# A change to a kernel

A Trainium2 kernel in raw Bass for eight cores. Each change is traced through the code before it is run; then its result is given, and at the end why.

## The inputs

From the reference program:

~~~python
kernel_name = 'mk_seq_preln_d1_jaxref_1024_432f44'
def setup_inputs(seed: int = 0):
    np.random.seed(seed)
    _w = jnp.asarray
    def _L0_attn_setup():
        import jax, jax.numpy as jnp
        import numpy as np
        B, T, D = (4, 4096, 1024)
        def _rmsnorm(y, w):
            return y * jax.lax.rsqrt(jnp.mean(y * y, axis=-1, keepdims=True) + 1e-06) * w
        key = jax.random.key(seed)
        ks = jax.random.split(key, 6)
        std = np.sqrt(2.0 / D).astype(np.float32)
        return {'x': jax.random.normal(ks[0], (B, T, D), dtype=jnp.float32), 'Wr': jax.random.normal(ks[1], (D, D), dtype=jnp.float32) * std, 'Wk': jax.random.normal(ks[2], (D, D), dtype=jnp.float32) * std, 'Wv': jax.random.normal(ks[3], (D, D), dtype=jnp.float32) * std, 'Wo': jax.random.normal(ks[4], (D, D), dtype=jnp.float32) * std, 'decay': jnp.ones((D,), dtype=jnp.float32) * 0.99, 'ln_w': jnp.ones((D,), dtype=jnp.float32)}
    _L0_attn_in = _L0_attn_setup()
    def _L0_ffn_setup():
        import jax, jax.numpy as jnp
        import numpy as np
        ALPHA = 1.0
        key = jax.random.key(seed)
        ks = jax.random.split(key, 7)
        B, S, IN, OUT = (8, 8192, 1024, 1024)
        RANK, DDIM, UDIM = (4, 100, 50)
        return {'hidden_states': jax.random.normal(ks[0], (B, S, IN), dtype=jnp.float32), 'W': jax.random.normal(ks[1], (OUT, IN), dtype=jnp.float32) * 0.02, 'b': jax.random.normal(ks[2], (OUT,), dtype=jnp.float32) * 0.02, 'lora_down': jax.random.normal(ks[3], (RANK, DDIM), dtype=jnp.float32) * 0.1, 'lora_up': jax.random.normal(ks[4], (UDIM, RANK), dtype=jnp.float32) * 0.1, 'down_aux': jax.random.normal(ks[5], (DDIM, IN), dtype=jnp.float32) * 0.03, 'up_aux': jax.random.normal(ks[6], (OUT, UDIM), dtype=jnp.float32) * 0.03}
    _L0_ffn_in = _L0_ffn_setup()
    _d = {
        "L0_attn_x": _L0_attn_in["x"],
        "L0_attn_Wr": _L0_attn_in["Wr"],
        "L0_attn_Wk": _L0_attn_in["Wk"],
        "L0_attn_Wv": _L0_attn_in["Wv"],
        "L0_attn_Wo": _L0_attn_in["Wo"],
        "L0_attn_decay": _L0_attn_in["decay"],
        "L0_attn_ln_w": _L0_attn_in["ln_w"],
        "L0_ffn_W": _L0_ffn_in["W"],
        "L0_ffn_b": _L0_ffn_in["b"],
        "L0_ffn_lora_down": _L0_ffn_in["lora_down"],
        "L0_ffn_lora_up": _L0_ffn_in["lora_up"],
        "L0_ffn_down_aux": _L0_ffn_in["down_aux"],
        "L0_ffn_up_aux": _L0_ffn_in["up_aux"],
    }
    _x0 = _d["L0_attn_x"]
    _d["L0_attn_x"] = jax.random.normal(jax.random.fold_in(jax.random.key(seed), 1), (4, 4096, 1024), dtype=_x0.dtype)
    del _x0
    return _d
~~~

## The kernel

This version passes the check below.

~~~python
import numpy as np
import contextlib
import ml_dtypes
import concourse.bass as bass
import concourse.mybir as mybir
from concourse.bass_utils import run_bass_kernel_spmd
F32 = mybir.dt.float32
BF16 = mybir.dt.bfloat16
AF = mybir.ActivationFunctionType
ALU = mybir.AluOpType
B, T, D = 4, 4096, 1024
HALF = 2048
LN_CAP = 23.025850929940457
NP, NO, NG = 16, 32, 16
def build_nc():
    nc = bass.Bass("TRN2", target_bir_lowering=False)
    def dram(name, shape, kind="ExternalInput"):
        return nc.dram_tensor(name, shape, F32, kind=kind).ap()
    x_own = dram("x_own", [HALF, D])
    x_pre = dram("x_pre", [HALF, D])
    Wk_h = dram("WkT", [8, 128, D])
    Wv_h = dram("WvT", [8, 128, D])
    Wr_h = dram("WrT", [8, 128, D])
    Wo_h = dram("WoT", [8, 128, D])
    Wf_h = dram("WfT", [8, 128, D])
    cst_h = dram("cst", [128, 24])
    b_h = dram("b_row", [1, D])
    ldT_h = dram("ldT", [100, 4])
    luT_h = dram("luT", [4, 50])
    da_h = dram("down_aux", [100, D])
    uaT_h = dram("uaT", [50, D])
    id_h = nc.dram_tensor("ident", [128, 128], BF16, kind="ExternalInput").ap()
    out_h = dram("out", [HALF, D], kind="ExternalOutput")
    with contextlib.ExitStack() as stk:
        def sb(name, shape, dtype):
            return stk.enter_context(nc.sbuf_tensor(name, shape, dtype))
        def sem(name):
            return stk.enter_context(nc.semaphore(name))
        WK = sb("WK", [128, 8192], BF16)
        WV = sb("WV", [128, 8192], BF16)
        WR = sb("WR", [128, 8192], BF16)
        WO = sb("WO", [128, 8192], BF16)
        WF = sb("WF", [128, 8192], BF16)
        lnT = sb("lnT", [128, 4 * 8 * 512], BF16)
        yT = sb("yT", [128, 2 * 8 * 512], BF16)
        ln2T = sb("ln2T", [128, 2 * 8 * 128], BF16)
        lnc = [sb(f"lnc{k}", [128, D], BF16) for k in range(4)]
        XT = [sb(f"XT{k}", [128, D], F32) for k in range(3)]
        X1 = [sb(f"X1_{k}", [128, D], F32) for k in range(3)]
        XR = [sb(f"XR{k}", [128, D], F32) for k in range(2)]
        ET = [sb(f"ET{k}", [128, 1024], F32) for k in range(2)]
        KP = sb("KP", [128, 1024], F32)
        STA = [sb(f"STA{k}", [128, 512], F32) for k in range(2)]
        TH = [sb(f"TH{k}", [128, 512], F32) for k in range(2)]
        iota = sb("iota", [128, 1024], F32)
        bb = sb("bb", [128, D], F32)
        ident = sb("ident_t", [128, 128], BF16)
        junk = sb("junk", [128, 128], F32)
        warm = sb("warm", [128, 512], BF16)
        cst = sb("cst_t", [128, 24], F32)
        e8 = sb("e8", [128, 8], F32)
        dec = sb("dec", [128, 8], F32)
        lnd = sb("lnd", [128, 8], F32)
        nld = sb("nld", [128, 8], F32)
        cE = sb("cE", [128, 8], F32)
        tb = sb("tb", [128, 4], F32)
        bpre = sb("bpre", [128, 16], F32)
        bown = sb("bown", [128, 32], F32)
        acc = sb("acc", [128, 16], F32)
        carry = sb("carry", [128, 8], F32)
        kc_ = sb("kconst", [128, 4], F32)
        bn = sb("bn", [128, 4 * 12], F32)
        mv = sb("mv", [128, 48 * 2], F32)
        ve = sb("ve", [128, 48], F32)
        rs = sb("rs", [128, 48], F32)
        nb = sb("nb", [128, 48], F32)
        ssq = sb("ssq", [128, 16], F32)
        sqe = sb("sqe", [128, 16], F32)
        inv = sb("inv", [128, 16], F32)
        ldT = sb("ldT_t", [100, 4], BF16)
        luT = sb("luT_t", [4, 50], BF16)
        PS = stk.enter_context(nc.psum_tensor("PS", [128, 8 * 512], F32))
        da = yT[0:100, 4096:5120]
        m1 = yT[0:4, 5120:6144]
        uaT = yT[0:50, 6144:7168]
        m2 = yT[0:50, 7168:8192]
        d_cst = sem("d_cst")
        d_x = [sem(f"d_x{k}") for k in range(8)]
        d_wk = [sem(f"d_wk{k}") for k in range(8)]
        d_wv = [sem(f"d_wv{k}") for k in range(8)]
        d_wr = [sem(f"d_wr{k}") for k in range(8)]
        d_wf = [sem(f"d_wf{k}") for k in range(2)]
        d_wo = [sem(f"d_wo{k}") for k in range(2)]
        d_lora = sem("d_lora")
        d_bb = sem("d_bb")
        d_id = sem("d_id")
        d_xr = [sem(f"d_xr{k}") for k in range(4)]
        d_st = [sem(f"d_st{k}") for k in range(5)]
        p_k, p_v, p_r = sem("p_k"), sem("p_v"), sem("p_r")
        p_s, p_o, p_f, p_m = sem("p_s"), sem("p_o"), sem("p_f"), sem("p_m")
        p_t, p_t2 = sem("p_t"), sem("p_t2")
        v_pro = sem("v_pro")
        v_kc = sem("v_kc")
        v_bn, v_mv, v_ve = sem("v_bn"), sem("v_mv"), sem("v_ve")
        v_bn2, v_mv2, v_ve2 = sem("v_bn2"), sem("v_mv2"), sem("v_ve2")
        v_sq = sem("v_sq")
        v_uk, v_uv = sem("v_uk"), sem("v_uv")
        v_car = sem("v_car")
        v_st, v_cc, v_y = sem("v_st"), sem("v_cc"), sem("v_y")
        v_ss, v_x1, v_oa, v_out = sem("v_ss"), sem("v_x1"), sem("v_oa"), sem("v_out")
        v_m = sem("v_m")
        a_pro = sem("a_pro")
        a_e, a_th = sem("a_e"), sem("a_th")
        a_ap, a_ev = sem("a_ap"), sem("a_ev")
        a_ap2, a_ev2 = sem("a_ap2"), sem("a_ev2")
        g_init = sem("g_init")
        g_wo = sem("g_wo")
        g_rs, g_nb, g_rs2, g_nb2 = sem("g_rs"), sem("g_nb"), sem("g_rs2"), sem("g_nb2")
        g_inv = sem("g_inv")
        block = stk.enter_context(nc.Block())
        def bank(k, n=1):
            return PS[:, k * 512:(k + n) * 512]
        def lnT_chunk(c):
            q, r = (c // 4) % 4, c % 4
            v = lnT[:, q * 4096:(q + 1) * 4096].rearrange("p (k t) -> p k t", k=8)
            return v[:, :, r * 128:(r + 1) * 128]
        def ln2T_chunk(g):
            s = g % 2
            return ln2T[:, s * 1024:(s + 1) * 1024].rearrange("p (k t) -> p k t", k=8)
        def y_tile(b, m):
            o = (b % 2) * 4096 + m * 512
            return yT[:, o:o + 512]
        def y_chunk(g, m):
            o = ((g // 4) % 2) * 4096 + m * 512 + (g % 4) * 128
            return yT[:, o:o + 128]
        def x_tile(c):
            if c < 8:
                return (XT + X1 + XR)[c]
            return XT[(c - 8) % 3]
        def x_sem(c):
            if c < 8:
                return d_x[c], 16
            return d_x[(c - 8) % 3], 16 * ((c - 8) // 3 + 2)
        def lnc_of(c):
            return lnc[c % 4] if c < 24 else lnc[c % 2]
        def turn_bank(c):
            k = (1, 5, 3, 7)[c % 4] if c < 8 else 6 + c % 2 if c < 23 else 1
            return bank(k).bitcast(BF16)
        def turns_of(n):
            return {3: (8, 9), 4: (10,), 5: (11,), 6: (12,), 7: (13, 14), 8: (15,),
                    }.get(n, (7 + n,) if n > 8 else ())
        def own_chunk(i):
            if i == 0:
                return 23
            return 24 + i // 2 if i < 16 and i % 2 == 1 else None
        def e_own(i):
            s = i % 4
            return ET[s // 2][:, (s % 2) * 512:(s % 2 + 1) * 512]
        def kp_own(i):
            return KP[:, (i % 2) * 512:(i % 2 + 1) * 512]
        def o_bank(g):
            return 6 if g in (13, 15) else 2
        def f_bank(g):
            return {13: 2, 15: 6}.get(g, 4)
        def sq_place(g):
            return bank(4 if g <= 12 else 0)[:, 0:128]
        def x1_of(g):
            return {14: XT[2], 15: KP}.get(g, X1[g % 3])
        def xr_of(g):
            return XT[g - 14] if g >= 14 else XR[g % 2]
        def xr_sem(g):
            return (d_xr[g - 12], 16) if g >= 14 else (d_xr[g % 2], 16 * (g // 2 + 1))
        def st_sem(g):
            return d_st[g - 11] if g >= 14 else d_st[g % 3]
        wf_stage = (X1[0], X1[1])
        wo_stage = (X1[2], XR[1])
        def sync_program(e):
            def x_load(c):
                src = x_pre if c < 16 else x_own
                r = c % 16
                e.dma_start(out=x_tile(c)[:], in_=src[r * 128:(r + 1) * 128, :]
                            ).then_inc(x_sem(c)[0], 16)
            def x_next(c):
                e.wait_ge(a_ap, c - 3 if c < 11 else c - 2)
                x_load(c)
            def residual(g):
                if g == 1:
                    e.wait_ge(g_wo, 8)
                elif 2 <= g < 14:
                    e.wait_ge(v_x1, g - 1)
                elif g >= 14:
                    e.wait_ge(a_ap, 32)
                e.dma_start(out=xr_of(g)[:], in_=x_own[g * 128:(g + 1) * 128, :]
                            ).then_inc(xr_sem(g)[0], 16)
            def store(g):
                e.wait_ge(v_out, g + 1)
                e.dma_start(out=out_h[g * 128:(g + 1) * 128, :], in_=x1_of(g)[:]
                            ).then_inc(st_sem(g), 16)
            e.dma_start(out=cst[:], in_=cst_h).then_inc(d_cst, 16)
            x_load(0)
            e.dma_start(out=ident[:], in_=id_h).then_inc(d_id, 16)
            x_load(2)
            e.wait_ge(d_x[0], 16)
            x_load(4)
            e.wait_ge(d_x[2], 16)
            x_load(6)
            for c in range(8, 28):
                x_next(c)
            residual(0)
            x_next(28)
            residual(1)
            for c in range(29, 32):
                x_next(c)
            for g in range(12):
                residual(g + 2)
                if g >= 1:
                    store(g - 1)
                if g in (6, 7):
                    residual(g + 8)
            for g in range(11, 15):
                store(g)
            for j in range(2):
                cols = slice(j * 512, (j + 1) * 512)
                e.wait_ge(v_out, 16 + j)
                e.dma_start(out=out_h[15 * 128:16 * 128, cols], in_=x1_of(15)[:, cols]
                            ).then_inc(st_sem(15), 16)
            e.wait_ge(d_st[0], 16 * 5)
            e.wait_ge(d_st[1], 16 * 5)
            e.wait_ge(d_st[2], 16 * 4)
            e.wait_ge(d_st[3], 16)
            e.wait_ge(d_st[4], 32)
        def tensor_program(e):
            def block_ready(q):
                e.wait_ge(a_ev, 4 * q + 4)
            def turn(c):
                e.wait_ge(a_ap, c + 1)
                if c == 0:
                    e.wait_ge(d_id, 16)
                if 4 <= c < 8:
                    e.wait_ge(a_ev, c - 3)
                elif 8 <= c < 23:
                    e.wait_ge(v_uv, 2)
                    e.wait_ge(a_ev, c - 1)
                elif c == 23:
                    e.wait_ge(v_uk, 16)
                else:
                    e.wait_ge(a_ev, c)
                    if c >= 29:
                        e.wait_ge(a_ev2, c - 29)
                for k in range(8):
                    ins = e.transpose(turn_bank(c)[:, k * 128:(k + 1) * 128],
                                      lnc_of(c)[:, k * 128:(k + 1) * 128], ident[:])
                ins.then_inc(p_t, 1)
            def turn_second(g):
                e.wait_ge(a_ap2, g + 1)
                e.wait_ge(a_ev, min(30 + g, 32))
                if g >= 1:
                    e.wait_ge(a_ev2, g)
                src = lnc[2 + g % 2]
                for k in range(8):
                    ins = e.transpose(bank(1).bitcast(BF16)[:, k * 128:(k + 1) * 128],
                                      src[:, k * 128:(k + 1) * 128], ident[:])
                ins.then_inc(p_t2, 1)
            def proj_half(psum, W, m, q, h):
                for kc in range(8):
                    o = (q % 4) * 4096 + kc * 512 + h * 256
                    ins = e.matmul(psum[:, h * 256:(h + 1) * 256],
                                   W[:, m * 1024 + kc * 128:m * 1024 + (kc + 1) * 128],
                                   lnT[:, o:o + 256], start=(kc == 0), stop=(kc == 7))
                return ins
            def proj(psum, W, m, q):
                for kc in range(8):
                    o = (q % 4) * 4096 + kc * 512
                    ins = e.matmul(psum, W[:, m * 1024 + kc * 128:
                                           m * 1024 + (kc + 1) * 128],
                                   lnT[:, o:o + 512], start=(kc == 0), stop=(kc == 7))
                return ins
            def k_bank(n):
                return 2 * (n % 2)
            def v_bank(n):
                return 6 if n == 1 else 4
            e.wait_ge(v_kc, 3)
            for _ in range(24):
                e.matmul(bank(0), warm[:, 0:128], warm[:], start=True, stop=True)
            turn(0)
            turn(1)
            turn(2)
            e.wait_ge(a_ev, 2)
            e.wait_ge(d_wk[0], 16)
            proj_half(bank(0), WK, 0, 0, 0)
            e.wait_ge(d_wv[0], 16)
            proj_half(bank(4), WV, 0, 0, 0)
            turn(3)
            turn(4)
            e.wait_ge(a_ev, 4)
            proj_half(bank(0), WK, 0, 0, 1)
            proj_half(bank(4), WV, 0, 0, 1)
            turn(5)
            e.wait_ge(d_wk[1], 16)
            proj(bank(2), WK, 1, 0)
            turn(6)
            e.wait_ge(d_wv[1], 16)
            proj(bank(6), WV, 1, 0)
            turn(7)
            e.wait_ge(a_ev, 6)
            proj_half(bank(1), WK, 0, 1, 0)
            proj_half(bank(5), WV, 0, 1, 0)
            e.wait_ge(a_ev, 8)
            proj_half(bank(1), WK, 0, 1, 1).then_inc(p_k, 1)
            proj_half(bank(5), WV, 0, 1, 1).then_inc(p_v, 1)
            proj(bank(3), WK, 1, 1).then_inc(p_k, 1)
            proj(bank(7), WV, 1, 1).then_inc(p_v, 1)
            for n in range(2, NP):
                blk, m = n // 8, n % 8
                if n < 8:
                    e.wait_ge(d_wk[m], 16)
                if n == 8:
                    block_ready(2)
                e.wait_ge(v_uk, n - 1)
                proj(bank(k_bank(n)), WK, m, 2 * blk)
                if n == 8:
                    for c in turns_of(n):
                        turn(c)
                    e.wait_ge(v_uv, n)
                    proj(bank(v_bank(n)), WV, m, 2 * blk)
                    block_ready(3)
                proj(bank(k_bank(n) + 1), WK, m, 2 * blk + 1).then_inc(p_k, 1)
                if n < 8:
                    e.wait_ge(d_wv[m], 16)
                if n != 8:
                    for c in turns_of(n):
                        turn(c)
                    e.wait_ge(v_uv, 1 if n == 2 else n)
                    proj(bank(v_bank(n)), WV, m, 2 * blk)
                proj(bank(v_bank(n) + 1), WV, m, 2 * blk + 1).then_inc(p_v, 1)
            def low_rank(k):
                pair = 2 if k % 2 == 0 else 4
                if k == 0:
                    e.wait_ge(v_uk, 16)
                    e.wait_ge(d_lora, 64)
                elif k == 1:
                    e.wait_ge(v_uv, 16)
                    e.wait_ge(v_m, 1)
                elif k == 2:
                    e.wait_ge(v_m, 2)
                else:
                    e.wait_ge(v_m, k - 1)
                for j in range(2):
                    cols = slice(j * 512, (j + 1) * 512)
                    if k == 0:
                        ins = e.matmul(bank(pair + j)[0:4, :], ldT[:], da[:, cols],
                                       start=True, stop=True)
                    elif k == 1:
                        ins = e.matmul(bank(pair + j)[0:50, :], luT[:], m1[:, cols],
                                       start=True, stop=True)
                    else:
                        kc = k - 2
                        ins = e.matmul(bank(pair + j),
                                       m2[:, kc * 128:(kc + 1) * 128],
                                       uaT[:, cols], start=True, stop=True)
                ins.then_inc(p_m, 1)
            def squares(g):
                e.wait_ge(v_y, 8 * (g // 4) + 8)
                if g == 0:
                    e.wait_ge(v_m, 10)
                elif 2 <= g <= 12:
                    e.wait_ge(v_oa, g - 1)
                elif g >= 13:
                    e.wait_ge(a_th, NO)
                    e.wait_ge(v_ss, g)
                for m in range(8):
                    ins = e.matmul(sq_place(g), y_chunk(g, m), y_chunk(g, m),
                                   start=(m == 0), stop=(m == 7))
                ins.then_inc(p_s, 1)
            def out_proj(g):
                if g == 0:
                    e.wait_ge(g_wo, 8)
                    e.wait_ge(v_m, 10)
                elif g == 13:
                    e.wait_ge(v_uv, 16 + NO)
                elif g >= 14:
                    e.wait_ge(v_x1, g - 1)
                else:
                    e.wait_ge(v_x1, g)
                o = o_bank(g)
                for m in range(8):
                    for j in range(2):
                        ins = e.matmul(bank(o + j), y_chunk(g, m),
                                       WO[:, m * 1024 + j * 512:
                                          m * 1024 + (j + 1) * 512],
                                       start=(m == 0), stop=(m == 7))
                ins.then_inc(p_o, 1)
            def ffn(g):
                e.wait_ge(a_ev2, g + 1)
                if g in (13, 15):
                    e.wait_ge(v_x1, g + 1 if g == 15 else 15)
                elif g == 14:
                    e.wait_ge(v_oa, 13)
                elif g >= 1:
                    e.wait_ge(v_oa, g)
                if g <= 11:
                    e.wait_ge(v_ss, g + 2)
                o = f_bank(g)
                def product(m, j):
                    return e.matmul(bank(o + j), ln2T_chunk(g)[:, m, :],
                                    WF[:, m * 1024 + j * 512:m * 1024 + (j + 1) * 512],
                                    start=(m == 0), stop=(m == 7))
                if g < 15:
                    for m in range(8):
                        product(m, 0)
                        ins = product(m, 1)
                    ins.then_inc(p_f, 1)
                else:
                    for j in range(2):
                        for m in range(8):
                            ins = product(m, j)
                        ins.then_inc(p_f, 1)
            for i in range(NO):
                b, m = i // 8, i % 8
                if m == 0:
                    block_ready(4 + b)
                e.wait_ge(v_uk, 16 + i)
                if i == 0:
                    e.wait_ge(a_ev, 23)
                proj(bank(6), WK, m, 4 + b).then_inc(p_k, 1)
                if own_chunk(i) is not None:
                    turn(own_chunk(i))
                if i >= 1:
                    e.wait_ge(v_uv, 16 + i)
                proj(bank(7), WV, m, 4 + b).then_inc(p_v, 1)
                if b == 0:
                    e.wait_ge(d_wr[m], 16)
                if i >= 1:
                    e.wait_ge(a_th, i)
                proj(bank(0), WR, m, 4 + b).then_inc(p_r, 1)
                if b == 0:
                    for k in ((0,), (1,), (2,), (3,), (4,), (5,), (6, 7), (8, 9))[m]:
                        low_rank(k)
                elif m % 2 == 1:
                    g = (b - 1) * 4 + m // 2
                    if g >= 1:
                        turn_second(g - 1)
                    squares(g)
                    out_proj(g)
                    if g >= 1:
                        ffn(g - 1)
            squares(12)
            out_proj(12)
            turn_second(11)
            squares(13)
            out_proj(13)
            ffn(11)
            squares(14)
            out_proj(14)
            turn_second(12)
            squares(15)
            out_proj(15)
            turn_second(13)
            ffn(12)
            turn_second(14)
            ffn(13)
            turn_second(15)
            ffn(14)
            ffn(15)
        def vector_program(e):
            def stats(c):
                s, n = x_sem(c)
                e.wait_ge(s, n)
                o = (c % 4) * 12
                x = x_tile(c)
                if c >= 4:
                    e.wait_ge(v_mv, c - 3)
                e.bn_stats(bn[:, o:o + 6], x[:, 0:512]).then_inc(v_bn, 1)
                e.bn_stats(bn[:, o + 6:o + 12], x[:, 512:1024]).then_inc(v_bn, 1)
                e.wait_ge(v_bn, 2 * c + 2)
                e.bn_aggr(mv[:, 2 * c:2 * c + 2], bn[:, o:o + 12]).then_inc(v_mv, 1)
                e.wait_ge(v_mv, c + 1)
                e.tensor_scalar_add(ve[:, c:c + 1], mv[:, 2 * c + 1:2 * c + 2], 1e-5
                                    ).then_inc(v_ve, 1)
            e.memset(kc_[:, 0:1], LN_CAP).then_inc(v_kc, 1)
            e.memset(kc_[:, 2:3], -0.5).then_inc(v_kc, 1)
            e.memset(warm[:], 0.0).then_inc(v_kc, 1)
            for c in range(5):
                stats(c)
            e.wait_ge(a_pro, 1)
            e.tensor_scalar_add(e8[:], e8[:], 1.0).then_inc(v_pro, 1)
            e.wait_ge(v_pro, 1)
            e.reciprocal(dec[:], e8[:]).then_inc(v_pro, 1)
            e.wait_ge(v_pro, 2)
            e.tensor_scalar_max(dec[:], dec[:], 1e-7).then_inc(v_pro, 1)
            for b in range(4):
                e.tensor_scalar_add(tb[:, b:b + 1], cst[:, 17:18], 512.0 * b
                                    ).then_inc(v_pro, 1)
            for c in range(5, 8):
                stats(c)
            e.wait_ge(a_pro, 2)
            e.tensor_scalar_mul(nld[:], lnd[:], -1.0).then_inc(v_pro, 1)
            e.tensor_scalar_mul(bpre[:, 0:8], lnd[:], 2047.0).then_inc(v_pro, 1)
            e.tensor_scalar_mul(bpre[:, 8:16], lnd[:], 1023.0).then_inc(v_pro, 1)
            e.wait_ge(v_pro, 10)
            for b in range(4):
                e.tensor_scalar(bown[:, 8 * b:8 * b + 8], lnd[:], tb[:, b:b + 1],
                                LN_CAP, ALU.mult, ALU.add).then_inc(v_pro, 1)
            for n in range(NP):
                m = n % 8
                e.wait_ge(p_k, n + 1)
                e.wait_ge(a_e, n + 1)
                if n == 0:
                    e.wait_ge(a_pro, 3)
                if n >= 1:
                    e.wait_ge(v_uv, n)
                e.scalar_tensor_tensor(KP[:], ET[n % 2][:], cE[:, m:m + 1],
                                       bank(2 * (n % 2), 2), ALU.min, ALU.mult
                                       ).then_inc(v_uk, 1)
                stats(8 + n)
                e.wait_ge(p_v, n + 1)
                e.wait_ge(v_uk, n + 1)
                e.scalar_tensor_tensor(KP[:], KP[:], 1.0, bank(6 if n == 1 else 4, 2),
                                       ALU.mult, ALU.mult,
                                       accum_out=acc[:, n:n + 1]).then_inc(v_uv, 1)
            e.wait_ge(v_uv, 16)
            e.tensor_add(carry[:], acc[:, 0:8], acc[:, 8:16]).then_inc(v_car, 1)
            e.wait_ge(v_car, 1)
            e.tensor_scalar(carry[:], carry[:], cst[:, 16:17], None, ALU.mult
                            ).then_inc(v_car, 1)
            def low_rank(k):
                pair = 2 if k % 2 == 0 else 4
                e.wait_ge(p_m, k + 1)
                if k == 0:
                    e.tensor_copy(m1, bank(pair, 2)[0:4, :]).then_inc(v_m, 1)
                elif k == 1:
                    e.tensor_copy(m2, bank(pair, 2)[0:50, :]).then_inc(v_m, 1)
                else:
                    kc = k - 2
                    e.wait_ge(d_wf[kc % 2], 16 * (kc // 2 + 1))
                    e.tensor_tensor(WF[:, kc * 1024:(kc + 1) * 1024],
                                    wf_stage[kc % 2][:], bank(pair, 2), ALU.add
                                    ).then_inc(v_m, 1)
            def gate(i):
                b, m = i // 8, i % 8
                e.wait_ge(a_th, i + 1)
                e.wait_ge(v_st, i + 1)
                if b >= 2:
                    e.wait_ge(p_o, 4 * (b - 1))
                e.scalar_tensor_tensor(y_tile(b, m), TH[i % 2][:], 1.0,
                                       STA[i % 2][:], ALU.add, ALU.mult
                                       ).then_inc(v_y, 1)
                e.tensor_copy(carry[:, m:m + 1], STA[i % 2][:, 511:512]
                              ).then_inc(v_cc, 1)
            def sum_squares(g):
                e.wait_ge(p_s, g + 1)
                if g == 0:
                    e.wait_ge(d_id, 16)
                e.scalar_tensor_tensor(
                    junk[:], sq_place(g), 1.0,
                    ident[:], ALU.mult, ALU.mult,
                    accum_out=ssq[:, g:g + 1]).then_inc(v_ss, 1)
                e.wait_ge(v_ss, g + 1)
                e.tensor_scalar(sqe[:, g:g + 1], ssq[:, g:g + 1], 1.0 / 1024.0, 4e-6,
                                ALU.mult, ALU.add).then_inc(v_sq, 1)
            def residual(g):
                e.wait_ge(p_o, g + 1)
                e.wait_ge(g_inv, g + 1)
                s, n = xr_sem(g)
                e.wait_ge(s, n)
                if 3 <= g < 14:
                    e.wait_ge(d_st[g % 3], 16 * (g // 3))
                x1 = x1_of(g)
                e.scalar_tensor_tensor(x1[:], bank(o_bank(g), 2), inv[:, g:g + 1],
                                       xr_of(g)[:], ALU.mult, ALU.add
                                       ).then_inc(v_x1, 1)
                o = (g % 4) * 12
                e.wait_ge(v_x1, g + 1)
                e.bn_stats(bn[:, o:o + 6], x1[:, 0:512]).then_inc(v_bn2, 1)
                e.bn_stats(bn[:, o + 6:o + 12], x1[:, 512:1024]).then_inc(v_bn2, 1)
                e.wait_ge(v_bn2, 2 * g + 2)
                e.bn_aggr(mv[:, 64 + 2 * g:66 + 2 * g], bn[:, o:o + 12]
                          ).then_inc(v_mv2, 1)
                e.wait_ge(v_mv2, g + 1)
                e.tensor_scalar_add(ve[:, 32 + g:33 + g], mv[:, 65 + 2 * g:66 + 2 * g],
                                    1e-5).then_inc(v_ve2, 1)
            def finish(g):
                x1 = x1_of(g)
                e.wait_ge(p_f, g + 1)
                e.wait_ge(a_ap2, g + 1)
                e.tensor_tensor(x1[:], x1[:], bank(f_bank(g), 2), ALU.add
                                ).then_inc(v_oa, 1)
                e.wait_ge(v_oa, g + 1 if g < 14 else 16)
                if g == 0:
                    e.wait_ge(d_bb, 16)
                e.tensor_tensor(x1[:], x1[:], bb[:], ALU.add).then_inc(v_out, 1)
            def finish_last():
                x1 = x1_of(15)
                e.wait_ge(a_ap2, 16)
                e.tensor_tensor(x1[:], x1[:], bb[:], ALU.add).then_inc(v_oa, 1)
                finish(14)
                for j in range(2):
                    cols = slice(j * 512, (j + 1) * 512)
                    e.wait_ge(p_f, 16 + j)
                    e.tensor_tensor(x1[:, cols], x1[:, cols], bank(f_bank(15) + j),
                                    ALU.add).then_inc(v_out, 1)
            done = 0
            for i in range(NO):
                b, m = i // 8, i % 8
                e.wait_ge(p_k, 16 + i + 1)
                e.wait_ge(a_e, 16 + i + 1)
                e.scalar_tensor_tensor(kp_own(i), e_own(i), 1.0, bank(6),
                                       ALU.min, ALU.mult).then_inc(v_uk, 1)
                if i > done:
                    gate(done)
                    done += 1
                e.wait_ge(p_v, 16 + i + 1)
                e.wait_ge(v_uk, 16 + i + 1)
                e.tensor_tensor(kp_own(i), kp_own(i), bank(7), ALU.mult
                                ).then_inc(v_uv, 1)
                e.wait_ge(v_uv, 16 + i + 1)
                if b == 0:
                    e.wait_ge(v_car, 2)
                else:
                    e.wait_ge(v_cc, i - 7)
                e.tensor_tensor_scan(out=STA[i % 2][:],
                                     data0=dec[:, m:m + 1].to_broadcast([128, 512]),
                                     data1=kp_own(i), initial=carry[:, m:m + 1],
                                     op0=ALU.mult, op1=ALU.add).then_inc(v_st, 1)
                if b == 0:
                    for k in ((0,), (1,), (2,), (3,), (4,), (5,), (6, 7), (8, 9))[m]:
                        low_rank(k)
                if b <= 1 and m % 2 == 0:
                    stats(24 + i // 2)
                if b >= 1 and m % 2 == 1:
                    g = (b - 1) * 4 + m // 2
                    sum_squares(g)
                    gate(done)
                    done += 1
                    residual(g)
                    if g >= 1:
                        finish(g - 1)
            sum_squares(12)
            residual(12)
            sum_squares(13)
            residual(13)
            finish(11)
            sum_squares(14)
            residual(14)
            sum_squares(15)
            residual(15)
            finish(12)
            finish(13)
            finish_last()
        def scalar_program(e):
            def x_load(c):
                e.dma_start(out=x_tile(c)[:], in_=x_pre[c * 128:(c + 1) * 128, :]
                            ).then_inc(x_sem(c)[0], 16)
            def staging_free(c):
                if c >= 4:
                    e.wait_ge(p_t, c - 3 if c < 26 else c - 1)
            def normalise(c):
                e.wait_ge(g_nb, c + 1)
                staging_free(c)
                e.activation(out=lnc_of(c)[:], in_=x_tile(c)[:], func=AF.Identity,
                             bias=nb[:, c:c + 1], scale=rs[:, c:c + 1]
                             ).then_inc(a_ap, 1)
            def evacuate(c):
                e.wait_ge(p_t, c + 1)
                if c >= 16:
                    e.wait_ge(p_v, 8 if c < 24 else 16)
                e.activation(out=lnT_chunk(c),
                             in_=turn_bank(c).rearrange("p (k t) -> p k t", k=8),
                             func=AF.Copy).then_inc(a_ev, 1)
            def decay_prefix(n):
                blk, m = n // 8, n % 8
                if n >= 2:
                    e.wait_ge(v_uk, n - 1)
                e.activation(out=ET[n % 2][:], in_=iota[:], func=AF.Exp,
                             scale=nld[:, m:m + 1],
                             bias=bpre[:, n:n + 1]).then_inc(a_e, 1)
            def decay_own(i):
                m = i % 8
                if i < 4:
                    e.wait_ge(v_uk, 15 + i // 2)
                else:
                    e.wait_ge(v_uk, 16 + i - 3)
                e.activation(out=e_own(i), in_=iota[:, 0:512], func=AF.Exp,
                             scale=lnd[:, m:m + 1],
                             bias=bown[:, i:i + 1]).then_inc(a_e, 1)
            def tanh(i):
                e.wait_ge(p_r, i + 1)
                if i >= 2:
                    e.wait_ge(v_y, i - 1)
                e.activation(out=TH[i % 2][:], in_=bank(0), func=AF.Tanh, scale=0.5
                             ).then_inc(a_th, 1)
            def normalise_second(g):
                e.wait_ge(g_nb2, g + 1)
                if g < 2:
                    e.wait_ge(p_t, 23 + g)
                else:
                    e.wait_ge(p_t2, g - 1)
                k = 32 + g
                e.activation(out=lnc[2 + g % 2][:], in_=x1_of(g)[:],
                             func=AF.Identity, bias=nb[:, k:k + 1],
                             scale=rs[:, k:k + 1]).then_inc(a_ap2, 1)
            def evacuate_second(g):
                e.wait_ge(p_t2, g + 1)
                if g >= 2:
                    e.wait_ge(p_f, g - 1)
                e.activation(out=ln2T_chunk(g),
                             in_=bank(1).bitcast(BF16).rearrange("p (k t) -> p k t", k=8),
                             func=AF.Copy).then_inc(a_ev2, 1)
            x_load(1)
            x_load(3)
            e.wait_ge(v_kc, 1)
            e.activation(out=kc_[:, 1:2], in_=kc_[:, 0:1], func=AF.Exp
                         )
            e.wait_ge(d_x[1], 16)
            x_load(5)
            normalise(0)
            for c in range(1, 8):
                normalise(c)
                if c == 1:
                    x_load(7)
                evacuate(c - 1)
                if c == 2:
                    e.wait_ge(d_cst, 16)
                    e.activation(out=e8[:], in_=cst[:, 0:8], func=AF.Exp, scale=-1.0
                                 ).then_inc(a_pro, 1)
                if c == 5:
                    e.wait_ge(v_pro, 3)
                    e.activation(out=lnd[:], in_=dec[:], func=AF.Ln
                                 ).then_inc(a_pro, 1)
                    e.wait_ge(a_pro, 2)
                    e.activation(out=cE[:], in_=lnd[:], func=AF.Exp, scale=2047.0,
                                 bias=kc_[:, 0:1]).then_inc(a_pro, 1)
            evacuate(7)
            e.wait_ge(g_init, 1)
            e.wait_ge(v_pro, 10)
            decay_prefix(0)
            decay_prefix(1)
            for n in range(NP):
                if n == 8:
                    evacuate(15)
                normalise(8 + n)
                if n + 2 < NP:
                    decay_prefix(n + 2)
                if n != 8:
                    for c in turns_of(n):
                        evacuate(c)
            e.wait_ge(v_pro, 14)
            decay_own(0)
            decay_own(1)
            for i in range(NO):
                b, m = i // 8, i % 8
                if own_chunk(i) is not None:
                    evacuate(own_chunk(i))
                tanh(i)
                if m % 2 == 1 and i >= 11:
                    evacuate_second((b - 1) * 4 + m // 2 - 1)
                if m % 2 == 0 and i >= 10:
                    normalise_second((i - 10) // 2)
                if i + 2 < NO:
                    decay_own(i + 2)
                if b <= 1 and m % 2 == 0:
                    normalise(24 + i // 2)
            normalise_second(11)
            evacuate_second(11)
            normalise_second(12)
            normalise_second(13)
            evacuate_second(12)
            evacuate_second(13)
            normalise_second(14)
            evacuate_second(14)
            normalise_second(15)
            evacuate_second(15)
        def gpsimd_program(e):
            def rsqrt_first(c):
                e.wait_ge(v_ve, c + 1)
                if c == 0:
                    e.wait_ge(v_kc, 2)
                e.tensor_tensor(rs[:, c:c + 1], ve[:, c:c + 1], kc_[:, 2:3], ALU.pow
                                ).then_inc(g_rs, 1)
                e.wait_ge(g_rs, c + 1)
                e.tensor_scalar(nb[:, c:c + 1], mv[:, 2 * c:2 * c + 1],
                                rs[:, c:c + 1], -1.0, ALU.mult, ALU.mult
                                ).then_inc(g_nb, 1)
            def rsqrt_gate(g):
                e.wait_ge(v_sq, g + 1)
                e.tensor_tensor(inv[:, g:g + 1], sqe[:, g:g + 1], kc_[:, 2:3], ALU.pow
                                ).then_inc(g_inv, 1)
            def rsqrt_second(g):
                c = 32 + g
                e.wait_ge(v_ve2, g + 1)
                e.tensor_tensor(rs[:, c:c + 1], ve[:, c:c + 1], kc_[:, 2:3], ALU.pow
                                ).then_inc(g_rs2, 1)
                e.wait_ge(g_rs2, g + 1)
                e.tensor_scalar(nb[:, c:c + 1], mv[:, 2 * c:2 * c + 1],
                                rs[:, c:c + 1], -1.0, ALU.mult, ALU.mult
                                ).then_inc(g_nb2, 1)
            def weights(dst, src, m, s):
                e.dma_start(out=dst[:, m * 1024:(m + 1) * 1024], in_=src[m]
                            ).then_inc(s[m], 16)
            e.wait_ge(d_x[0], 16)
            weights(WK, Wk_h, 0, d_wk)
            weights(WV, Wv_h, 0, d_wv)
            rsqrt_first(0)
            weights(WK, Wk_h, 1, d_wk)
            rsqrt_first(1)
            weights(WV, Wv_h, 1, d_wv)
            rsqrt_first(2)
            e.iota(iota[:], pattern=[[1, 1024]], base=0, channel_multiplier=0,
                   allow_small_or_imprecise_dtypes=True).then_inc(g_init, 1)
            for m in range(2, 7):
                rsqrt_first(m + 1)
                weights(WK, Wk_h, m, d_wk)
                weights(WV, Wv_h, m, d_wv)
            weights(WK, Wk_h, 7, d_wk)
            weights(WV, Wv_h, 7, d_wv)
            def wf_load(kc):
                if kc >= 2:
                    e.wait_ge(v_m, 2 + kc - 1)
                e.dma_start(out=wf_stage[kc % 2][:], in_=Wf_h[kc]
                            ).then_inc(d_wf[kc % 2], 16)
            def wo_load(kc):
                if kc >= 2:
                    e.wait_ge(g_wo, kc - 1)
                e.dma_start(out=wo_stage[kc % 2][:], in_=Wo_h[kc]
                            ).then_inc(d_wo[kc % 2], 16)
            e.dma_start(out=ldT[:], in_=ldT_h).then_inc(d_lora, 16)
            e.dma_start(out=luT[:], in_=luT_h).then_inc(d_lora, 16)
            e.dma_start(out=da, in_=da_h).then_inc(d_lora, 16)
            e.dma_start(out=uaT, in_=uaT_h).then_inc(d_lora, 16)
            e.wait_ge(a_ap, 8)
            for c in range(8, 24):
                rsqrt_first(c)
                if 14 <= c < 22:
                    weights(WR, Wr_h, c - 14, d_wr)
                if 15 <= c < 23:
                    wo_load(c - 15)
                if c >= 16:
                    kc = c - 16
                    e.wait_ge(d_wo[kc % 2], 16 * (kc // 2 + 1))
                    if kc == 0:
                        e.wait_ge(d_cst, 16)
                    e.tensor_scalar(WO[:, kc * 1024:(kc + 1) * 1024],
                                    wo_stage[kc % 2][:], cst[:, 8 + kc:9 + kc], None,
                                    ALU.mult).then_inc(g_wo, 1)
            wf_load(0)
            wf_load(1)
            e.dma_start(out=bb[:], in_=b_h.broadcast_to((128, D))).then_inc(d_bb, 16)
            rsqrt_first(24)
            rsqrt_first(25)
            wf_load(2)
            wf_load(3)
            rsqrt_first(26)
            wf_load(4)
            wf_load(5)
            rsqrt_first(27)
            wf_load(6)
            wf_load(7)
            rsqrt_first(28)
            for g in range(16):
                rsqrt_gate(g)
                rsqrt_second(g)
                if g < 3:
                    rsqrt_first(29 + g)
        block.sync(sync_program)
        block.tensor(tensor_program)
        block.vector(vector_program)
        block.scalar(scalar_program)
        block.gpsimd(gpsimd_program)
    return nc
_nc_cache = None
def kernel(**inputs):
    global _nc_cache
    def arr(name):
        return np.ascontiguousarray(np.asarray(inputs[name], dtype=np.float32))
    def by_feature(w):
        return np.ascontiguousarray(
            w.reshape(8, 128, 8, 128).transpose(0, 3, 2, 1).reshape(8, 128, D))
    def by_row(w):
        return np.ascontiguousarray(w.T.reshape(8, 128, D))
    x = arr("L0_attn_x")
    shared = {
        "WkT": by_feature(arr("L0_attn_Wk")),
        "WvT": by_feature(arr("L0_attn_Wv")),
        "WrT": by_feature(arr("L0_attn_Wr")),
        "WoT": by_row(arr("L0_attn_Wo")),
        "WfT": by_row(arr("L0_ffn_W")),
        "b_row": arr("L0_ffn_b").reshape(1, D),
        "ldT": np.ascontiguousarray(arr("L0_ffn_lora_down").T),
        "luT": np.ascontiguousarray(arr("L0_ffn_lora_up").T),
        "down_aux": arr("L0_ffn_down_aux"),
        "uaT": np.ascontiguousarray(arr("L0_ffn_up_aux").T),
        "ident": np.eye(128, dtype=ml_dtypes.bfloat16),
    }
    decay8 = arr("L0_attn_decay").reshape(8, 128).T
    lnw8 = arr("L0_attn_ln_w").reshape(8, 128).T
    if _nc_cache is None:
        _nc_cache = build_nc()
    nc = _nc_cache
    in_maps = []
    for cid in range(8):
        b, h = cid // 2, cid % 2
        cst = np.zeros((128, 24), np.float32)
        cst[:, 0:8] = decay8
        cst[:, 8:16] = lnw8
        cst[:, 16] = float(h)
        cst[:, 17] = float(h * HALF)
        in_maps.append(dict(
            shared, cst=cst,
            x_own=np.ascontiguousarray(x[b, h * HALF:(h + 1) * HALF]),
            x_pre=np.ascontiguousarray(x[b, 0:HALF])))
    res = run_bass_kernel_spmd(nc, in_maps, core_ids=list(range(8)))
    out = np.empty((B, T, D), np.float32)
    for cid in range(8):
        b, h = cid // 2, cid % 2
        out[b, h * HALF:(h + 1) * HALF] = res.results[cid]["out"]
    return out
~~~

## The check

Each version is built for the chip and then run in the instruction-level simulator with its race detector on. The run must end, and the outputs must be finite and agree with the reference within bounds. A version can fail by a data race, a semaphore race, a deadlock, NaN or inf, wrong values, a read of memory that it has not written, or a refusal by the build. The simulator fills memory that was never written with NaN and refuses most reads of bytes that still belong to an earlier tile.

## Change 1, to the kernel above

~~~diff
--- before.py
+++ after.py
@@ -117,6 +117,7 @@
         g_wo = sem("g_wo")
         g_rs, g_nb, g_rs2, g_nb2 = sem("g_rs"), sem("g_nb"), sem("g_rs2"), sem("g_nb2")
         g_inv = sem("g_inv")
+        g_out = sem("g_out")
         block = stk.enter_context(nc.Block())
         def bank(k, n=1):
             return PS[:, k * 512:(k + n) * 512]
@@ -193,7 +194,10 @@
                 e.dma_start(out=xr_of(g)[:], in_=x_own[g * 128:(g + 1) * 128, :]
                             ).then_inc(xr_sem(g)[0], 16)
             def store(g):
-                e.wait_ge(v_out, g + 1)
+                if g < 11:
+                    e.wait_ge(g_out, g + 1)
+                else:
+                    e.wait_ge(v_out, g - 10)
                 e.dma_start(out=out_h[g * 128:(g + 1) * 128, :], in_=x1_of(g)[:]
                             ).then_inc(st_sem(g), 16)
             e.dma_start(out=cst[:], in_=cst_h).then_inc(d_cst, 16)
@@ -221,7 +225,7 @@
                 store(g)
             for j in range(2):
                 cols = slice(j * 512, (j + 1) * 512)
-                e.wait_ge(v_out, 16 + j)
+                e.wait_ge(v_out, 5 + j)
                 e.dma_start(out=out_h[15 * 128:16 * 128, cols], in_=x1_of(15)[:, cols]
                             ).then_inc(st_sem(15), 16)
             e.wait_ge(d_st[0], 16 * 5)
@@ -423,11 +427,11 @@
                 if i == 0:
                     e.wait_ge(a_ev, 23)
                 proj(bank(6), WK, m, 4 + b).then_inc(p_k, 1)
-                if own_chunk(i) is not None:
-                    turn(own_chunk(i))
                 if i >= 1:
                     e.wait_ge(v_uv, 16 + i)
                 proj(bank(7), WV, m, 4 + b).then_inc(p_v, 1)
+                if own_chunk(i) is not None:
+                    turn(own_chunk(i))
                 if b == 0:
                     e.wait_ge(d_wr[m], 16)
                 if i >= 1:
@@ -585,9 +589,9 @@
                 e.wait_ge(a_ap2, g + 1)
                 e.tensor_tensor(x1[:], x1[:], bank(f_bank(g), 2), ALU.add
                                 ).then_inc(v_oa, 1)
+                if g < 11:
+                    return
                 e.wait_ge(v_oa, g + 1 if g < 14 else 16)
-                if g == 0:
-                    e.wait_ge(d_bb, 16)
                 e.tensor_tensor(x1[:], x1[:], bb[:], ALU.add).then_inc(v_out, 1)
             def finish_last():
                 x1 = x1_of(15)
@@ -606,6 +610,8 @@
                 e.wait_ge(a_e, 16 + i + 1)
                 e.scalar_tensor_tensor(kp_own(i), e_own(i), 1.0, bank(6),
                                        ALU.min, ALU.mult).then_inc(v_uk, 1)
+                if b <= 1 and m % 2 == 0:
+                    stats(24 + i // 2)
                 if i > done:
                     gate(done)
                     done += 1
@@ -625,8 +631,6 @@
                 if b == 0:
                     for k in ((0,), (1,), (2,), (3,), (4,), (5,), (6, 7), (8, 9))[m]:
                         low_rank(k)
-                if b <= 1 and m % 2 == 0:
-                    stats(24 + i // 2)
                 if b >= 1 and m % 2 == 1:
                     g = (b - 1) * 4 + m // 2
                     sum_squares(g)
@@ -736,14 +740,11 @@
             decay_prefix(0)
             decay_prefix(1)
             for n in range(NP):
-                if n == 8:
-                    evacuate(15)
-                normalise(8 + n)
+                for c in turns_of(n):
+                    evacuate(c)
                 if n + 2 < NP:
                     decay_prefix(n + 2)
-                if n != 8:
-                    for c in turns_of(n):
-                        evacuate(c)
+                normalise(8 + n)
             e.wait_ge(v_pro, 14)
             decay_own(0)
             decay_own(1)
@@ -785,6 +786,12 @@
                 e.wait_ge(v_sq, g + 1)
                 e.tensor_tensor(inv[:, g:g + 1], sqe[:, g:g + 1], kc_[:, 2:3], ALU.pow
                                 ).then_inc(g_inv, 1)
+            def bias(g):
+                e.wait_ge(v_oa, g + 1)
+                if g == 0:
+                    e.wait_ge(d_bb, 16)
+                x1 = x1_of(g)
+                e.tensor_tensor(x1[:], x1[:], bb[:], ALU.add).then_inc(g_out, 1)
             def rsqrt_second(g):
                 c = 32 + g
                 e.wait_ge(v_ve2, g + 1)
@@ -859,6 +866,8 @@
             for g in range(16):
                 rsqrt_gate(g)
                 rsqrt_second(g)
+                if 1 <= g <= 11:
+                    bias(g - 1)
                 if g < 3:
                     rsqrt_first(29 + g)
         block.sync(sync_program)
~~~

### Trace

**Step 1. The hunks in order.**
- Semaphore `g_out` is added.
- `store(g)` waits on `g_out` at g+1 for g < 11 and on `v_out` at g-10 otherwise.
- The last two half stores wait on `v_out` 5+j.
- Tensor: in the own loop `turn(own_chunk(i))` (bank 1) moves from before the V product (bank 7) to after it.
- `finish(g)` returns before the `bb` add for g < 11, and its `d_bb` wait goes.
- Vector: `stats(24 + i // 2)` moves up, to just after the `kp_own` product.
- Scalar: in the prefix loop the order becomes evacuate, `decay_prefix(n+2)`, `normalise(8+n)`; the n == 8 special case goes.
- GpSimd: `bias(g)` does the `bb` add in place on `x1_of(g)`, called for 0..10 from the last loop.

**Step 2. `v_out` counts.** Its remaining increments come from `finish(11)`, `finish(12)`, `finish(13)`, `finish(14)` inside `finish_last`, then two halves: 1, 2, 3, 4, 5, 6. `store(11)` waits 1, `store(14)` waits 4, the halves wait 5 and 6. `g_out` runs 1..11 from `bias(0)`..`bias(10)`, and `store(0)`..`store(10)` wait 1..11. No other wait on `v_out` is printed.

**Step 3. Order around X1 under `bias`.** Can the GpSimd write meet another access? Vector's `finish(g)` first waits `a_ap2` g+1, so `normalise_second(g)` has read x1; it then writes x1 and increments `v_oa`. `bias` holds `e.wait_ge(v_oa, g + 1)`, and `v_oa` 1..11 come only from `finish(0)`..`finish(10)` in order. The store waits `g_out`. The next writer of the slot is `residual(g+3)`, which waits `d_st[g % 3]`: for g+3 = 3 it is 16 (store 0), for 13 it is 64 on `d_st[1]` (stores 1, 4, 7, 10). Every link is a completion increment. The Trainium skill (GPSIMD Engine Reference) warns that Q7 cores are not ordered between consecutive Pool instructions; here x1 comes from Vector and `bb` from a DMA, both waited for, and the operands use equal partitions. Operands are fp32 in SBUF, legal for GpSimd.

**Step 4. The lost `d_bb` wait on Vector.** `finish(11)` and `finish_last` still read `bb`. Is the broadcast load ordered before them? GpSimd waits `d_bb` 16 in `bias(0)`, at loop g = 1. Its later `rsqrt_gate(2)` brings `g_inv` to 3, and Vector's `residual(2)` holds `e.wait_ge(g_inv, g + 1)`, that is 3, long before `finish(11)`. The GpSimd sequencer cannot issue that gate before its wait is met, so the order carries over to Vector.

**Step 5. Can `bias` stall GpSimd in a cycle?** At g = 1 `bias(0)` now stands before `rsqrt_first(30)`. It needs `v_oa` 1 from `finish(0)`, at Vector i = 11.
- `finish(0)` needs `p_f` 1, so Tensor i = 11: `turn(29)`, `turn_second(0)`, `squares(1)`, `out_proj(1)`, `ffn(0)`.
- `turn(29)` needs `normalise(29)`, fed by `rsqrt_first(29)` at g = 0, before any bias.
- `turn_second(0)` needs `a_ap2` 1 (Scalar i = 10) and `a_ev` 30 (Scalar i = 11).
- `ffn(0)` needs `a_ev2` 1 (Scalar i = 11) and `v_ss` 2 (Vector, earlier in i = 11).
- Vector's `residual(1)`, ahead of `finish(0)`, needs `g_inv` 2, given by `rsqrt_gate(1)` before `bias(0)`.

None needs chunk 30. `normalise(30)` is at Scalar i = 12 and `turn(30)` at Tensor i = 13. At g = 2, `bias(1)` needs `finish(1)` at i = 13, which needs `turn(30)` and `normalise_second(1)` only; chunk 31 is normalised at Scalar i = 14 and turned at i = 15. A middle trip, g = 6: `residual(6)` needs gate 6, which sits after `bias(4)`, which needs `finish(4)`, issued by Vector before `residual(6)`. At g = 11, `bias(10)` needs `finish(10)` at i = 31, after `residual(11)`. `residual(13)` needs store 10 and gate 13, both reachable from there.

On sync, at loop g, `residual(g+2)` precedes `store(g-1)`, so the load Vector needs for `residual(g+2)` is not behind a store that waits for it.

**Step 6. Scalar prefix reorder.** Does any evacuation now wait for a turn whose normalise comes later in its own queue?
- n = 0..2: `turns_of` is empty; chunks 8, 9, 10 are normalised.
- n = 3: evacuate 8, 9; `turn(9)` needs `a_ap` 10, met at n = 1.
- n = 7: evacuate 13, 14; `turn(14)` needs `a_ap` 15, met by `normalise(14)` at n = 6.
- n = 8: evacuate 15, normalised at n = 7; Tensor's `block_ready(3)` wants `a_ev` 16, as met here.
- n = 9: evacuate 16, normalised at n = 8.
- n = 15: evacuate 22, normalised at n = 14.

The evacuation at n also delays `decay_prefix(n+2)`. Vector at n needs `a_e` n+1, supplied two trips earlier. Tensor's turn at n comes after waits `v_uk` n-1 and, in order, earlier trips' `v_uv`; these use decays up to n-2. `normalise(8+n)` after `decay_prefix(n+2)` waits `v_uk` n+1, and Vector gives that before `stats(8+n)`, so nothing is inverted. Staging holds: `normalise(23)` waits `p_t` 20, reached by `turn(19)` at Tensor n = 12. Loads follow `a_ap` c-2, three chunks back, so x for chunk 8+n waits only for trip n-3.

**Step 7. Turn after V.** Bank 7 at i = 0: `a_ev` 23 is waited before K, so turn banks 6 and 7 are drained. For i >= 1, V waits `v_uv` 16+i, Vector's read at i-1. `turn(23)` keeps its `v_uk` 16 for bank 1, and bank 0 for R is covered by K's own wait `v_uk` 16. Deadlock question: V at i needs Vector i-1, which needs V at i-1 and `gate` with `a_th` up to i-1, from Scalar i-2 or earlier. Scalar's evacuate at i then waits the turn, and `tanh(i)` waits R, both later on Tensor. Bank 1 sharing is still held by `a_ev2` c-29: `turn(31)` at i = 15 waits 2, met by `evacuate_second(1)` at Scalar i = 13.

**Step 8. Stats moved up.** `stats(24)` at i = 0 waits for a load gated by `a_ap` 22, met in the prefix. `stats(28)` at i = 8 needs `a_ap` 26 (Scalar i = 2); `stats(31)` at i = 14 needs `a_ap` 29 (Scalar i = 8). The `bn` slots shared with `residual` are safe because each routine ends past `v_mv` or `v_mv2` for its own aggregate. The later `v_uk` wait before rereading `kp_own` remains. `rsqrt_first(26)` follows `wf_load(3)`, waiting `v_m` 4 from i = 3, before Scalar needs chunk 26 at i = 4.

**Step 9. Weighing.** No fault was met. The riskiest new access is Vector's read of `bb` without its own wait, closed by `e.wait_ge(g_inv, g + 1)` behind GpSimd's `d_bb` wait; the arithmetic is unchanged. The forecast is a pass, with residual doubt over a missed cycle among five queues.

Verdict before the run: it passes the check (chance of passing: 90 in 100).

### Result

The version passed the check. It also gave the right result on a Trainium2 chip.

## Why change 1 passed

A near version deadlocked:

~~~text
DeadlockException: Deadlock detected!
simulate(): machine quiescent with 5 timeline(s) still parked — deadlock:
  Core 0: PL waits for DVE, DVE waits for PL.
  Core 0: PL is stuck at I-4890 (EventSemaphore, just before kernel.py:794): v_oa (Sem175) is 11 and must be >= 12. DVE I-4057 (TensorTensor, kernel.py:590) would add 1, but comes 13 instructions after I-4044, where DVE is stuck; 4 more instructions would add to it.
  Core 0: DVE is stuck at I-4044 (EventSemaphore, just before kernel.py:573): g_inv (Sem191) is 13 and must be >= 14. PL I-4893 (TensorTensor, kernel.py:787) would add 1, but comes 3 instructions after I-4890, where PL is stuck; 2 more instructions would add to it.
[cut]
~~~

From that version to this one:

~~~diff
--- before.py
+++ after.py
@@ -195,8 +195,8 @@
                             ).then_inc(xr_sem(g)[0], 16)
             def store(g):
-                if g < 12:
+                if g < 11:
                     e.wait_ge(g_out, g + 1)
                 else:
-                    e.wait_ge(v_out, g - 11)
+                    e.wait_ge(v_out, g - 10)
                 e.dma_start(out=out_h[g * 128:(g + 1) * 128, :], in_=x1_of(g)[:]
                             ).then_inc(st_sem(g), 16)
@@ -226,5 +226,5 @@
             for j in range(2):
                 cols = slice(j * 512, (j + 1) * 512)
-                e.wait_ge(v_out, 4 + j)
+                e.wait_ge(v_out, 5 + j)
                 e.dma_start(out=out_h[15 * 128:16 * 128, cols], in_=x1_of(15)[:, cols]
                             ).then_inc(st_sem(15), 16)
@@ -590,5 +590,5 @@
                 e.tensor_tensor(x1[:], x1[:], bank(f_bank(g), 2), ALU.add
                                 ).then_inc(v_oa, 1)
-                if g < 12:
+                if g < 11:
                     return
                 e.wait_ge(v_oa, g + 1 if g < 14 else 16)
@@ -867,5 +867,5 @@
                 rsqrt_gate(g)
                 rsqrt_second(g)
-                if 1 <= g <= 12:
+                if 1 <= g <= 11:
                     bias(g - 1)
                 if g < 3:
~~~

The easiest break was the point where GpSimd stops taking the bias adds. `bias(g)` waits `v_oa` g+1, so every later `rsqrt_gate` in that queue waits for `finish(g)`. Inside the loop Vector runs `residual(g)` and then `finish(g - 1)`: at i = 31 it is `residual(11)`, then `finish(10)`. `bias(10)`, after gate 11, therefore has its count coming without gate 12. After the loop the order changes: `residual(12)`, `residual(13)`, then `finish(11)`.

The near version had `if 1 <= g <= 12:`, so `bias(11)` stood before gate 13. Its message shows the cycle: PL waits for `v_oa` 12 (it is 11), which `finish(11)` gives; DVE waits for `g_inv` 14 (it is 13) in `residual(13)`, which only `rsqrt_gate(13)` gives, three instructions behind PL's wait.

The line `if 1 <= g <= 11:` prevents that. With it `if g < 11:` in `finish` and `store`, and the waits `g - 10` and `5 + j`, leave the `bb` add of chunk 11 to Vector and keep the counts whole: `g_out` ends at 11, `v_out` at 6. The rule comes from the code and the message: a wait holds everything after it in its engine's queue.

The trace in hindsight. The forecast was right. Step 5 decided it: `bias(10)` needs `finish(10)` at i = 31, and gates 12 and 13 follow without a further bias. It does not say that `finish(11)` stands after `residual(13)`, the reason the bound cannot be one higher.

Step 6 is false in "Loads follow `a_ap` c-2": `x_next` waits `c - 3 if c < 11 else c - 2`, so chunks 8, 9 and 10 wait for counts 5, 6 and 7, all given before the prefix loop. The conclusion stands. In step 5 the word "only" for `finish(1)` is too narrow: `residual(2)`, issued before it, also needs `g_inv` 3, but gate 2 stands before `bias(1)`, so that conclusion stands too.

The pass settles, in the simulator, the doubt in step 9 about a missed cycle among five queues; the chip's right result is separate evidence.

To carry over. When work that waits on another engine moves into a queue that also feeds that engine, compare both queues' orders at the last moved item and after the loop ends, where the producer may change its order.
